# State-space, attention and dilated-convolution blocks over a batch of images

A Trainium2 kernel in raw Bass, and a series of changes to it. Each change is traced through the code, then its result is given.

The kernel carries eight samples of 256 channels by 1024 positions through a multi-scale state-space block, an attention block, a dilated-convolution block and a second attention block, the first read from a group norm of `xin` and the rest normalized from `xr`. Each of the five engines runs its own stream over the batch: sync issues the DMAs, the tensor engine writes matmuls into the eight-bank tensor `PS`, scalar and vector evacuate it, and gpsimd helps to combine the results in SBUF. Attention handles each group of four heads and half of the queries as one of four phases, finding row maxima for a phase, turning them with a transpose and feeding them back as two extra contraction rows. Semaphores wrapped in `Signal` order the work on the samples: a wait for count `k` of sample `b` asks for `b * self.per + k`.

## The inputs

The reference program's inputs, by name, type and shape:

~~~text
x: float32 [8, 256, 32, 32]
L0_conv_in_w: float32 [256, 256]
L0_conv_in_b: float32 [256]
L0_conv_c1_w: float32 [128, 128]
L0_conv_c1_b: float32 [128]
L0_conv_c2_w: float32 [128, 128, 2, 2]
L0_conv_c2_b: float32 [128]
L0_conv_c3_w: float32 [128, 128, 2, 2]
L0_conv_c3_b: float32 [128]
L0_conv_out_w: float32 [256, 128]
L0_conv_out_b: float32 [256]
L0_conv_xw1: float32 [40, 128]
L0_conv_dtw1: float32 [128, 8]
L0_conv_dtb1: float32 [128]
L0_conv_Al1: float32 [128, 16]
L0_conv_Dv1: float32 [128]
L0_conv_g1: float32 [128]
L0_conv_be1: float32 [128]
L0_conv_xw2: float32 [40, 128]
L0_conv_dtw2: float32 [128, 8]
L0_conv_dtb2: float32 [128]
L0_conv_Al2: float32 [128, 16]
L0_conv_Dv2: float32 [128]
L0_conv_g2: float32 [128]
L0_conv_be2: float32 [128]
L0_conv_xw3: float32 [40, 128]
L0_conv_dtw3: float32 [128, 8]
L0_conv_dtb3: float32 [128]
L0_conv_Al3: float32 [128, 16]
L0_conv_Dv3: float32 [128]
L0_conv_g3: float32 [128]
L0_conv_be3: float32 [128]
L1_conv_qkv_w: float32 [768, 256]
L1_conv_qkv_b: float32 [768]
L1_conv_proj_w: float32 [256, 256]
L1_conv_proj_b: float32 [256]
L2_conv_wdw: float32 [4, 64, 1, 3, 3]
L2_conv_bdw: float32 [4, 64]
L2_conv_gdw: float32 [4, 64]
L2_conv_bedw: float32 [4, 64]
L2_conv_mdw: float32 [4, 64]
L2_conv_vdw: float32 [4, 64]
L2_conv_ws: float32 [4, 4, 1, 1]
L2_conv_bs: float32 [4]
L2_conv_gs: float32 [4]
L2_conv_bes: float32 [4]
L2_conv_ms: float32 [4]
L2_conv_vs: float32 [4]
L2_conv_wo: float32 [256, 256, 1, 1]
L2_conv_bo: float32 [256]
L2_conv_go: float32 [256]
L2_conv_beo: float32 [256]
L2_conv_mo: float32 [256]
L2_conv_vo: float32 [256]
L3_conv_w_qkv: float32 [256, 768]
L3_conv_b_qkv: float32 [768]
L3_conv_w_out: float32 [256, 256]
L3_conv_b_out: float32 [256]
L3_conv_gamma1: float32 [256]
L3_conv_beta1: float32 [256]
L3_conv_gamma2: float32 [256]
L3_conv_beta2: float32 [256]
~~~

## The kernel

This version passes the check below. Parts that the changes do not touch are left out, as marked.

~~~python
from contextlib import ExitStack
import concourse.bass as bass
from concourse import mybir
F32 = mybir.dt.float32
F32R = mybir.dt.float32r
ACT = mybir.ActivationFunctionType
ALU = mybir.AluOpType
AX = mybir.AxisListType
P = 128
B, C, HH, WW = 8, 256, 32, 32
L = HH * WW
CT = C // P
N = 512
NC = L // N
HEADS, DH = 8, 32
GH = 4
GROUPS = HEADS // GH
KT = L // P
D_IN, NST, R_DT = 128, 16, 8
DPG = P // NST
SG = D_IN // DPG
L2, L3 = L // 4, L // 16
W3 = L2 + L3
COLS = 2 * L + W3
PASS_AT = (0, L, 2 * L)
PASS_W = (L, L, W3)
SUM_LATE = 6
SUM_AFTER_NORM = 8
Y_AT, MEAN_AT, CENTER_AT, SQUARE_AT, VAR_AT, ROOT_AT, SCALE_AT = 3, 5, 4, 5, 7, 7, 8
RATES = (1, 6, 12, 18)
TAPS = [(1, 1)] + [(y, x) for y in range(3) for x in range(3) if (y, x) != (1, 1)]
SCALE = float(DH) ** -0.5
PHASES = GROUPS * NC
HALF_ROWS = (5, 4, 4, 4, 5, 5, 5, 0)
TURN_AT = 7
AHEAD = 3
NORM_AT = 4
PHASE_ROWS = sum(HALF_ROWS) // NC
POOL_SUMS = (0, 1, 2, 3, 5, 6)
DVE_SUMS = (0, 1, 2, 3, 4, 5, 6)
SMALL_U = 1.0 / 128
WSEC = [("in_w", 2 * 256), ("c1", 128), ("c2", 4 * 128), ("c3", 4 * 128),
        ("xb", 3 * 128), ("xc", 3 * 128), ("out", 256),
        ("qkv1", 2 * 768), ("proj1", 2 * 256), ("wo", 2 * 256), ("qkv3", 2 * 768), ("out3", 2 * 256)]
WOFF, WTOT = {}, 0
for _n, _w in WSEC:
    WOFF[_n] = WTOT
    WTOT += _w
VSEC = [("in_b", 2), ("c1_b", 1), ("c2_b", 1), ("c3_b", 1), ("out_b", 2), ("dtb", 3), ("Dv", 3),
        ("g", 3), ("be", 3), ("Al", 3 * SG), ("qkv_b1", 6), ("proj_b", 2),
        ("bn_b", 6), ("bn_g", 6), ("bn_be", 6), ("bn_m", 6), ("bn_v", 6), ("wdw", 18), ("ws", 8),
        ("qkv_b3", 6), ("out3_b", 2), ("gamma1", 2), ("beta1", 2), ("gamma2", 2), ("beta2", 2)]
VOFF, VTOT = {}, 0
# ... lines 54 to 57 left out
    def __init__(self, sem, per):
        self.sem, self.per = sem, per
    def __call__(self, b, k):
        return self.sem, b * self.per + k
def build(nc, x, wpack, vpack, w8, out):
    with ExitStack() as ctx:
        sb = lambda name, shape, dt=F32: ctx.enter_context(nc.sbuf_tensor(name, shape, dt))
        def sig(name, per):
            return Signal(ctx.enter_context(nc.semaphore(name)), per)
        sem = lambda name: ctx.enter_context(nc.semaphore(name))
# ... lines 68 to 70 left out
        W = sb("W", [P, WTOT])
        V = sb("V", [P, VTOT])
# ... lines 73 to 80 left out
        e8 = sb("e8", [P, DPG])
        ysel = sb("ysel", [P, 4, 32])
        sel = sb("sel", [P, 8, P], F32R)
        DW = sb("DW", [P, 2, 9, P])
        MX = sb("MX", [P, 2, 256])
        Aneg = sb("Aneg", [P, 3 * SG])
        binv = sb("binv", [P, 6])
        bbias = sb("bbias", [P, 6])
        bes = sb("bes", [P, 3])
        eps = sb("eps", [P, 1])
        mhalf = sb("mhalf", [P, 1])
        small = sb("small", [P, 64])
        st = small[:, 0:24].rearrange("p (t c s) -> p t c s", t=2, c=2)
        msum = small[:, 24:26]
        dev = small[:, 46:54].rearrange("p (t q) -> p t q", t=2)
        dd = small[:, 54:62].rearrange("p (t q) -> p t q", t=2)
        m2 = small[:, 30:32]
        lnv = small[:, 32:34]
        rs = small[:, 34:36]
        sh = small[:, 36:38]
        tmp6 = small[:, 40:46]
        PS = ctx.enter_context(nc.psum_tensor("PS", [P, 8, N], F32))
        with ExitStack() as over:
            so = lambda name, shape, dt=F32: over.enter_context(nc.sbuf_tensor(name, shape, dt))
# ... lines 105 to 112 left out
        with ExitStack() as over:
            so = lambda name, shape, dt=F32: over.enter_context(nc.sbuf_tensor(name, shape, dt))
            QS = so("QS", [98, NC, HEADS, N], F32R)
            KS = so("KS", [98, HEADS, L], F32R)
            piece = so("piece", [P, 2, 2, L], F32R)
            Vt = so("Vt", [P, KT, C])
            PT = so("PT", [P, 3, GH, N])
            oT = so("oT", [P, CT, L])
            lr = so("lr", [P, 2, N])
            mx = so("mx", [P, NC, PHASE_ROWS])
            mboth = so("mboth", [P, PHASE_ROWS])
            nm = so("nm", [PHASE_ROWS, 2, P], F32R)
        with ExitStack() as over:
            so = lambda name, shape, dt=F32: over.enter_context(nc.sbuf_tensor(name, shape, dt))
            br = so("br", [P, 2, L])
            zm = so("zm", [P, 2, L])
            rl = so("rl", [P, 4, N])
        acc = piece.rearrange("p a b n -> p (a b n)").bitcast(F32).rearrange("p (s j n) -> p s j n", s=2, j=GH)
        pair = lambda a, e: lambda ps: (work[:, a, :], yv[:, e, :])[ps % 2][:, 0:PASS_W[ps]]
# ... lines 132 to 192 left out
        s_ps, p_sb = sig("s_ps", 128), sig("p_sb", 128)
        pv_ps, den_ln, den_rc = sig("pv_ps", 64), sig("den_ln", 8), sig("den_rc", 8)
        o_raw, o_sb = sig("o_raw", 8), sig("o_sb", 8)
        cm_ps, cm_d, cm_sq, cv_ps = sig("cm_ps", 4), sig("cm_d", 8), sig("cm_sq", 8), sig("cv_ps", 4)
        cv_ln, cv_rs, cn_n, cn_xa, cn_xb = sig("cv_ln", 4), sig("cv_rs", 4), sig("cn_n", 8), sig("cn_xa", 4), sig("cn_xb", 4)
        x3n = sig("x3n", 2)
        dw_ps, dw_sb, mix_ps, mix_sb = sig("dw_ps", 4), sig("dw_sb", 4), sig("mix_ps", 4), sig("mix_sb", 4)
        wo_sb = sig("wo_sb", 4)
        NLOAD = 16 * 7
        NBUILT = 21
        NPREP = 38
        def norm_job(k):
            return [(L, yv[:, 0, :], xg[:, 1, :], 0, 0), (L, yv[:, 1, :], xg[:, 1, :], 0, 0),
                    (W3, yv[:, 2, 0:W3], work[:, 2, 0:W3], 6, 4),
                    (W3, yv[:, 2, N:N + W3], work[:, 3, 0:W3], 7, 5)][k]
        by_chunk = lambda t: t.rearrange("p (c n) -> p c n", c=NC)
        out_v = out.rearrange("b (t p) n -> b p t n", p=P)
        x_v = x.rearrange("b (t p) n -> b p t n", p=P)
        block = ctx.enter_context(nc.Block())
        @block.sync
        def _(sp):
            sp.dma_start(xin[:, :, :], x_v[0]).then_inc(xin_here.sem, 16)
            sp.dma_start(V[:, :], vpack).then_inc(xr_free.sem, 16)
            sp.dma_start(W8[:, :, :, :], w8).then_inc(loaded, 16)
            cuts = [0, WOFF["c1"], WOFF["xb"], WOFF["qkv1"], WOFF["wo"], WOFF["qkv3"], WTOT]
            for a, e in zip(cuts, cuts[1:]):
                sp.dma_start(W[:, a:e], wpack[:, a:e]).then_inc(loaded, 16)
            def attention(b, a):
                for g in range(GROUPS):
                    n = 4 * a + 2 * g
                    def queries(j):
                        for blk, part in enumerate((0, 1, 0)):
                            sp.dma_start(QS[32 * blk:32 * blk + 32, :, GH * g + j, :].bitcast(F32),
                                         by_chunk(piece[32 * j:32 * j + 32, 0, part, :]).bitcast(F32)).then_inc(stackedq[g][j].sem, 16)
                    sp.wait_ge(*qk_rest(b, n + 1))
                    for j in range(AHEAD):
                        queries(j)
                    sp.wait_ge(*qk_rest(b, n + 2))
                    for j in range(GH):
                        for blk, part in enumerate((0, 0, 1)):
                            sp.dma_start(KS[32 * blk:32 * blk + 32, GH * g + j, :].bitcast(F32),
                                         piece[32 * j:32 * j + 32, 1, part, :].bitcast(F32)).then_inc(stackedk[g][j].sem, 16)
                        if j + AHEAD < GH:
                            queries(j + AHEAD)
                for ph in range(PHASES):
                    g, c = divmod(ph, NC)
                    sp.wait_ge(*nm_rest(b, PHASES * a + ph + 1))
                    for part in range(2):
                        sp.dma_start(QS[96 + part:97 + part, c, GH * g:GH * g + GH, :].bitcast(F32),
                                     nm[:, part, :].bitcast(F32)).then_inc(nm_in.sem, 16)
            def sample(b, last):
                sp.wait_ge(*x_new(b, 4))
                if not last:
                    sp.dma_start(xin[:, :, :], x_v[b + 1]).then_inc(xin_here.sem, 16)
                else:
                    sp.dma_start(xin[0:1, 0, 0:N], x_v[b][0:1, 0, 0:N]).then_inc(xin_here.sem, 16)
                attention(b, 0)
                attention(b, 1)
                sp.wait_ge(*x_new(b, 16))
                sp.dma_start(out_v[b], xr[:, :, :]).then_inc(xr_free.sem, 16)
            for b in range(B - 1):
                sample(b, False)
            sample(B - 1, True)
            sp.wait_ge(*xr_free(B - 1, 32))
        @block.gpsimd
        def _(pool):
            nb = [0]
            def step_(ins):
                nb[0] += 1
                ins.then_inc(built, 1)
                pool.wait_ge(built, nb[0])
# ... lines 264 to 279 left out
                step_(pool.tensor_copy(ysel[:, i, 8 * i:8 * i + 8], e8[:, :]))
            step_(pool.memset(sel32[:, :, :], 0.0))
            for base in (0, -64):
                s4 = sel32[:, :, :].rearrange("p g (d n) -> p g d n", n=NST)
                step_(pool.affine_select(out=s4, in_=s4, compare_op=ALU.not_equal, fill=1.0, base=base,
                                         pattern=[[-8, 8], [-1, 8], [0, NST]], channel_multiplier=1))
            step_(pool.memset(mean128[:, :], 1.0 / 128))
            step_(pool.memset(mean256[:, :], 1.0 / 256))
            step_(pool.memset(ones32[:, :], 1.0))
            step_(pool.memset(eps[:, :], 1e-5))
            step_(pool.memset(mhalf[:, :], -0.5))
            def sample(b):
                def rests(ps):
                    at, w = PASS_AT[ps], PASS_W[ps]
                    pool.wait_ge(*(sp_qu(b, 2) if ps == 0 else stepx(b, 2)))
                    pool.wait_ge(*heads_u(b, 2 * ps + 2))
                    for hh in range(2):
                        if hh == 1:
                            pool.wait_ge(*rests_pool(b, 2 * ps + 1))
                        r, ro = slice(64 * hh, 64 * hh + 64), slice(64 - 64 * hh, 128 - 64 * hh)
                        pool.tensor_tensor(ustk[ro, hh, at:at + w], ux_of(ps)[r, :], ustk[r, hh, at:at + w].bitcast(F32),
                                           ALU.subtract).then_inc(rests_pool.sem, 1)
                for ps in range(2):
                    at, w = PASS_AT[ps], PASS_W[ps]
                    tu, qu = work[:, ps % 2, 0:w], work[:, 10, 0:w]
                    pool.wait_ge(*sp_q(b, ps + 1))
                    pool.tensor_tensor(qu, qu, tu, ALU.mult).then_inc(sp_qu.sem, 1)
                    if ps >= 1:
                        rests(ps - 1)
                    if ps >= 1:
                        pool.wait_ge(*rests_pool(b, 2 * ps))
                    pool.wait_ge(*step(b, ps + 1))
                    pool.wait_ge(*f1_sb(b, 2))
                    pool.tensor_tensor(ux_of(ps), dl_of(ps), f1[:, :], ALU.mult).then_inc(stepx.sem, 1)
                rests(1)
                pool.wait_ge(*rests_pool(b, 4))
                for n in range(3 * SG):
                    ps, at = n // SG, PASS_AT[n // SG]
                    if n >= 6:
                        pool.wait_ge(*y_ps(b, (n - 6) // 4 + 1))
                    if n == 0:
                        pool.wait_ge(*crep_sb(b, 3))
                    slot = work[:, 6 + n % 6, :]
                    h = work[:, 4 + n % 2, :]
                    if ps < 2:
                        pool.wait_ge(*scanned(b, n + 1))
                        pool.tensor_tensor(slot, h, Crep[:, at:at + L], ALU.mult).then_inc(hC_sb.sem, 1)
                    else:
                        pool.wait_ge(*scanned(b, 32 + 4 * (n - 32) + 4))
                        two = lambda t: t.rearrange("p (d w) -> p d w", d=2)[:, :, 0:W3]
                        pool.tensor_tensor(two(slot), two(h), Crep[:, None, at:at + W3].broadcast_to((P, 2, W3)),
                                           ALU.mult).then_inc(hC_sb.sem, 1)
                pool.wait_ge(*x_new(b, 4))
                one = ones32[96:98, 0:1].broadcast_to((2, HEADS * L))
                pool.tensor_tensor(KS[96:98, :, :].rearrange("p h n -> p (h n)"), one, one,
                                   ALU.mult).then_inc(ones_in.sem, 1)
                for a in range(2):
                    for j in range(GH):
                        pool.wait_ge(*stackedq[1][j](b, (a + 1) * 48))
                        pool.wait_ge(*stackedk[1][j](b, (a + 1) * 48))
                    for ph in range(PHASES - 1):
                        if ph == 2:
                            pool.wait_ge(*pv_ps(b, (PHASES * a + 1) * KT))
                        for k in range(1, len(POOL_SUMS)):
                            i, total = key_step(a, ph, POOL_SUMS[k]), acc[:, ph % 2, :, :]
                            first = PT[:, key_step(a, ph, 0) % 3, :, :] if k == 1 else total
                            if k > 1:
                                pool.wait_ge(*sum_pool(b, pool_sums(a, ph, k - 1)))
                            pool.wait_ge(*p_sb(b, 2 * i + 2))
                            pool.tensor_tensor(total, first, PT[:, i % 3, :, :], ALU.add).then_inc(sum_pool.sem, 1)
                pool.wait_ge(*x_new(b, 16))
            for b in range(B):
                sample(b)
        @block.scalar
        def _(act):
            act.preload_act_table_set("natural_log_exp_and_others")
            act.wait_ge(loaded, NLOAD)
            act.wait_ge(xr_free.sem, 16)
            act.wait_ge(built, NBUILT)
            act.activation(Aneg[:, :], v("Al", 0, 3 * SG), ACT.Exp).then_inc(logged, 1)
            act.activation(tmp6, v("bn_v", 0, 6), ACT.Ln, bias=eps[:, :]).then_inc(logged, 1)
            act.wait_ge(logged, 2)
            act.activation(tmp6, tmp6, ACT.Exp, scale=-0.5).then_inc(logged, 1)
            def group_norm(b, s, X):
                act.wait_ge(*gn_gv(b, s + 1))
                act.activation(lnv, PS[:, 6, 0:2], ACT.Ln, scale=4.0 / L, bias=eps[:, :]).then_inc(gn_ln.sem, 1)
                act.wait_ge(*gn_ln(b, s + 1))
                act.activation(rs, lnv, ACT.Exp, scale=-0.5).then_inc(gn_rs.sem, 1)
                act.wait_ge(*gn_rs(b, s + 1))
                act.wait_ge(*gn_sh(b, s + 1))
                act.activation(xg[:, 1, :], X[:, 1, :], ACT.Identity, scale=rs[:, 1:2],
                               bias=sh[:, 1:2]).then_inc(gn_xb.sem, 1)
            def block0(b):
# ... lines 373 to 376 left out
                def head_of_input(ps):
                    at, w = PASS_AT[ps], PASS_W[ps]
                    act.wait_ge(*stepx(b, ps + 1))
                    for hh in range(2):
                        r = slice(64 * hh, 64 * hh + 64)
                        act.activation(ustk[r, hh, at:at + w], ux_of(ps)[r, :], ACT.Copy).then_inc(heads_u.sem, 1)
                for ps in range(3):
                    at, w = PASS_AT[ps], PASS_W[ps]
                    tu, tl = work[:, ps % 2, 0:w], work[:, 2 + ps % 2, 0:w]
                    act.wait_ge(*pre_ps(b, ps + 1))
                    if ps == 2:
                        act.wait_ge(*step(b, 1))
                    if ps < 2:
                        src = PS[:, (0, 6)[ps]:(0, 6)[ps] + 2, :].rearrange("p a n -> p (a n)")
                        act.activation(tu, src, ACT.Abs, bias=v("dtb", ps)).then_inc(sp_abs.sem, 1)
                    else:
                        act.activation(tu[:, 0:L2], PS[:, 4, 0:L2], ACT.Abs, bias=v("dtb", 1)).then_inc(sp_abs.sem, 1)
                        act.activation(tu[:, L2:W3], PS[:, 4, L2:W3], ACT.Abs, bias=v("dtb", 2)).then_inc(sp_abs.sem, 1)
                    for a_, e_, bias in (((0, w, v("dtb", ps)),) if ps < 2 else ((0, L2, v("dtb", 1)), (L2, W3, v("dtb", 2)))):
                        if ps < 2:
                            act.activation(work[:, 4 + ps, :], src, ACT.Relu, bias=bias).then_inc(sp_pos.sem, 1)
                        else:
                            act.activation(work[:, 4, a_:e_], PS[:, 4, a_:e_], ACT.Relu, bias=bias).then_inc(sp_pos.sem, 1)
                    if ps == 0:
                        act.wait_ge(*f2_ps(b, 1))
                        act.activation(f23[:, 0:L2], PS[:, 4, 0:L2], ACT.Identity, bias=v("c2_b")).then_inc(f2_sb.sem, 1)
                    act.wait_ge(*sp_abs(b, (1, 2, 4)[ps]))
                    act.activation(tu, tu, ACT.Exp, scale=-1.0).then_inc(sp_exp.sem, 1)
                    act.wait_ge(*sp_exp(b, ps + 1))
                    if ps == 2:
# ... lines 407 to 414 left out
                    act.activation(work[:, 9, 0:w], tu, ACT.Identity, bias=1.0).then_inc(sp_one.sem, 1)
                    act.activation(work[:, 10, 0:w], tu, ACT.Identity, scale=1.0 / 3, bias=mhalf[:, :]).then_inc(sp_q.sem, 1)
                    for dst, src_ps, done, bank in ((Brep, brep_ps, brep_sb, (2, 0, 6)), (Crep, crep_ps, crep_sb, (4, 2, 0))):
                        act.wait_ge(*src_ps(b, ps + 1))
                        src = PS[:, bank[ps]:bank[ps] + 2, :].rearrange("p a n -> p (a n)")[:, 0:w]
                        act.activation(dst[:, at:at + w], src, ACT.Copy).then_inc(done.sem, 1)
                    if ps == 1:
                        head_of_input(0)
                act.wait_ge(*z_ps(b, 2))
                act.activation(xg[:, 0, :], PS[:, 2:4, :].rearrange("p a n -> p (a n)"), ACT.Silu,
                               bias=v("in_b", 1)).then_inc(z_sb.sem, 1)
                act.preload_act_table_set("natural_log_exp_and_others")
                head_of_input(1)
                def norm_squares(k):
                    w, ybuf, t, mb, vb = norm_job(k)
                    act.wait_ge(*lm_d(b, k + 1))
                    act.activation(t, ybuf, ACT.Square).then_inc(lm_sq.sem, 1)
# ... lines 432 to 461 left out
            def chan_norm(b, s, X, gamma, beta):
# ... lines 463 to 467 left out
                for c in range(NC):
# ... lines 469 to 471 left out
                    act.wait_ge(*cv_ln(b, n + 1))
                    act.activation(rstd[:, c, :], rstd[:, c, :], ACT.Exp, scale=-0.5).then_inc(cv_rs.sem, 1)
                for c in range(NC):
                    n = NC * s + c
                    act.wait_ge(*cn_n(b, 2 * n + 2))
                    act.activation(X[:, 1, c * N:c * N + N], X[:, 1, c * N:c * N + N], ACT.Identity,
                                   scale=v(gamma, 1), bias=v(beta, 1)).then_inc(cn_xb.sem, 1)
            def attention(b, a):
                bq = ("qkv_b1", "qkv_b3")[a]
                for g in range(GROUPS):
                    for kind in range(2):
                        n = 2 * g + kind
                        act.wait_ge(*qk_ps(b, 4 * a + n + 1))
                        if g == 1:
                            for done in (stackedq, stackedk)[kind][0]:
                                act.wait_ge(*done(b, (a + 1) * 48))
                        src = PS[:, 2 * kind:2 * kind + 2, :].rearrange("p a n -> p (a n)")
                        act.activation(piece[:, kind, 0, :], src, ACT.Identity,
                                       bias=v(bq, 2 * kind + g)).then_inc(qk_head.sem, 1)
                for q in range(2):
                    act.wait_ge(*v_ps(b, 2 * a + q + 1))
                    act.activation(Vt[:, 4 * q:4 * q + 4, :].rearrange("p k c -> p (k c)"),
                                   PS[:, 2 * q:2 * q + 2, :].rearrange("p a n -> p (a n)"), ACT.Copy).then_inc(v_sb.sem, 1)
                def neg_max(ph):
                    n = PHASES * a + ph
                    act.wait_ge(*mt_ps(b, n + 1))
                    if ph >= 1:
                        act.wait_ge(*nm_in(b, 32 * n))
                    act.activation(nm[:, 0, :], PS[0:PHASE_ROWS, 6, 0:P], ACT.Copy, scale=-1.0).then_inc(nm_head.sem, 1)
                def reciprocals(j):
                    act.wait_ge(*pv_ps(b, (j + 1) * KT))
                    act.activation(lr[:, 0, :], PS[:, 1, :], ACT.Ln).then_inc(den_ln.sem, 1)
                    act.wait_ge(*den_ln(b, j + 1))
                    if j % PHASES >= 1:
                        act.wait_ge(*o_raw(b, j))
                    act.activation(lr[:, 1, :], lr[:, 0, :], ACT.Exp, scale=-1.0).then_inc(den_rc.sem, 1)
                neg_max(0)
                for ph in range(PHASES):
                    for kt in range(KT):
                        i = key_step(a, ph, kt)
                        if kt == 0 and ph >= 1:
                            reciprocals(PHASES * a + ph - 1)
                        if i % (PHASES * KT) >= 3:
                            act.wait_ge(*pv_ps(b, i - 2))
                            done = summed(a, *divmod(i % (PHASES * KT) - 3, KT))
                            if done:
                                act.wait_ge(*(sum_pool, sum_dve)[done[0]](b, done[1]))
                        for pr in range(2):
                            act.wait_ge(*s_ps(b, 2 * i + pr + 1))
                            act.activation(PT[:, i % 3, 2 * pr:2 * pr + 2, :], PS[:, 2 + 2 * pr:4 + 2 * pr, :],
                                           ACT.Exp, scale=SCALE).then_inc(p_sb.sem, 1)
                        if kt == TURN_AT and ph < PHASES - 1:
                            neg_max(ph + 1)
                reciprocals(PHASES * a + PHASES - 1)
# ... lines 526 to 536 left out
                        act.activation(zm[:, m, c * N:c * N + N], PS[:, 4 + n, :], ACT.Relu, scale=binv[:, 2 + m:3 + m],
                                       bias=bbias[:, 2 + m:3 + m]).then_inc(mix_sb.sem, 1)
                for m in range(2):
                    for c in range(NC):
                        n = 2 * m + c
                        act.wait_ge(*o_ps(b, 8 + n + 1))
                        act.activation(rl[:, n, :], PS[:, n, :], ACT.Relu, scale=binv[:, 4 + m:5 + m],
                                       bias=bbias[:, 4 + m:5 + m]).then_inc(wo_sb.sem, 1)
            group_norm(0, 0, xin)
            for b in range(B):
                block0(b)
                act.wait_ge(*x_new(b, 4))
                group_norm(b, 1, xr)
                attention(b, 0)
                act.wait_ge(*x_new(b, 8))
                group_norm(b, 2, xr)
                block2(b)
                act.wait_ge(*x_new(b, 12))
                group_norm(b, 3, xr)
# ... lines 556 to 561 left out
        def _(dve):
            dve.wait_ge(loaded, NLOAD)
            dve.wait_ge(xr_free.sem, 16)
            dve.wait_ge(built, NBUILT)
            dve.wait_ge(logged, 3)
            nprep = [0]
            def prep(ins):
                nprep[0] += 1
                ins.then_inc(prepared, 1)
                dve.wait_ge(prepared, nprep[0])
# ... lines 572 to 588 left out
            def stats(X, n):
                t, c = divmod(n, NC)
                dve.bn_stats(st[:, t, c, :], X[:, t, c * N:c * N + N]).then_inc(gn_st.sem, 1)
            def stats_of_new(b, n):
                dve.wait_ge(*x_new(b, n + 1))
                stats(xr, n % 4)
            quarter = st.rearrange("p t c (e k) -> p t (c e) k", e=2)
            def norm_sum(b, s):
                dve.wait_ge(*gn_st(b, 4 * s + 4))
                dve.tensor_reduce(msum, quarter[:, :, :, 1], AX.X, ALU.add).then_inc(gn_sum.sem, 1)
            def norm_squares(b, s):
                dve.wait_ge(*gn_gm(b, s + 1))
# ... lines 601 to 607 left out
                dve.wait_ge(*gn_q(b, s + 1))
                dve.tensor_reduce(m2, dd, AX.X, ALU.add).then_inc(gn_m2.sem, 1)
            def norm_apply(b, s, X):
                dve.wait_ge(*gn_rs(b, s + 1))
                dve.scalar_tensor_tensor(out=sh, in0=PS[:, 7, 0:2], scalar=-1.0, in1=rs, op0=ALU.mult,
                                         op1=ALU.mult).then_inc(gn_sh.sem, 1)
                dve.wait_ge(*gn_sh(b, s + 1))
                dve.tensor_scalar(xg[:, 0, :], X[:, 0, :], rs[:, 0:1], sh[:, 0:1], ALU.mult, ALU.add).then_inc(gn_xa.sem, 1)
            def group_norm(b, s, X):
                norm_sum(b, s)
                norm_squares(b, s)
                norm_apply(b, s, X)
            def block0(b):
# ... lines 621 to 677 left out
                def center(k):
                    w, y, t, mb, vb = norm_job(k)
                    dve.wait_ge(*lm_ps(b, k + 1))
                    src = PS[:, mb:mb + 2, :].rearrange("p a n -> p (a n)") if w > N else PS[:, mb, 0:w]
                    dve.tensor_tensor(y, y, src, ALU.subtract).then_inc(lm_d.sem, 1)
                def scale(k):
                    w, y, t, mb, vb = norm_job(k)
                    dve.wait_ge(*lv_rs(b, k + 1))
                    dve.wait_ge(*lm_d(b, k + 1))
                    dve.tensor_tensor(y, y, t, ALU.mult).then_inc(ln_n.sem, 1)
                nl = [0]
                def chain(ins):
                    nl[0] += 1
                    ins.then_inc(levels.sem, 1)
                    dve.wait_ge(*levels(b, nl[0]))
# ... lines 693 to 762 left out
                def up(fine, coarse, side):
                    fv = fine.rearrange("p (h i w j) -> p h i w j", i=2, w=side, j=2)
                    cv = coarse.rearrange("p (h w) -> p h w", w=side)
                    wide = cv[:, :, :, None].broadcast_to((P, side, side, 2))
                    for i in range(2):
                        chain(dve.tensor_tensor(fv[:, :, i, :, :], fv[:, :, i, :, :], wide, ALU.add))
# ... lines 769 to 771 left out
                dve.wait_ge(*z_sb(b, 1))
                dve.tensor_tensor(work[:, 11, :], y1, xg[:, 0, :], ALU.mult).then_inc(gated.sem, 1)
                for m in range(CT):
                    for c in range(NC):
# ... lines 776 to 800 left out
            def attention(b, a):
                bq = ("qkv_b1", "qkv_b3")[a]
                def rest(g, kind):
                    n = 2 * g + kind
                    dve.wait_ge(*qk_head(b, 4 * a + n + 1))
                    src = PS[:, 2 * kind:2 * kind + 2, :].rearrange("p a n -> p (a n)")
                    dve.scalar_tensor_tensor(out=piece[:, kind, 1, :], in0=src, scalar=v(bq, 2 * kind + g),
                                             in1=piece[:, kind, 0, :].bitcast(F32), op0=ALU.add,
                                             op1=ALU.subtract).then_inc(qk_rest.sem, 1)
                def row_max(n, cc):
                    at = n % PHASE_ROWS
                    dve.wait_ge(*r_ps(b, halves(a, n, cc) + 1))
                    dve.tensor_reduce(mx[:, cc, at:at + 1], PS[:, row_slot(n, cc), :], AX.X,
                                      ALU.max).then_inc(r_max.sem, 1)
                    if at == PHASE_ROWS - 1 and cc == NC - 1:
                        ph = n // PHASE_ROWS
                        dve.wait_ge(*r_max(b, halves(a, n, NC - 1) + 1))
                        if ph > 0:
                            dve.wait_ge(*mt_ps(b, PHASES * a + ph))
                        dve.tensor_tensor(mboth[:, :], mx[:, 0, :], mx[:, 1, :], ALU.max).then_inc(m_both.sem, 1)
                def neg_max(ph):
                    dve.wait_ge(*nm_head(b, PHASES * a + ph + 1))
                    dve.scalar_tensor_tensor(out=nm[:, 1, :], in0=PS[0:PHASE_ROWS, 6, 0:P], scalar=-1.0,
                                             in1=nm[:, 0, :].bitcast(F32), op0=ALU.mult,
                                             op1=ALU.subtract).then_inc(nm_rest.sem, 1)
                def normalize(ph):
                    g, c = divmod(ph, NC)
                    j, cs = PHASES * a + ph, slice(c * N, c * N + N)
                    dve.wait_ge(*den_rc(b, j + 1))
# ... lines 830 to 871 left out
                            between()
                        if n > 0 and first < 12:
                            stats_of_new(b, first + n - 1)
                if first < 12:
                    stats_of_new(b, first + 3)
            dve.wait_ge(*xin_here(0, 16))
            for n in range(CT * NC):
                stats(xin, n)
            group_norm(0, 0, xin)
            for b in range(B):
                block0(b)
                group_norm(b, 1, xr)
                attention(b, 0)
                residual(b, 4, "proj_b")
                group_norm(b, 2, xr)
                for m in range(CT):
                    for c in range(NC):
                        n = 2 * m + c
                        cs = slice(c * N, c * N + N)
# ... lines 891 to 897 left out
                for t in range(CT):
                    dve.wait_ge(*(cn_xa, cn_xb)[t](b, 2))
                    dve.tensor_tensor(xr[:, t, :], xr[:, t, :], xg[:, t, :], ALU.add).then_inc(x3n.sem, 1)
                attention(b, 1)
                dve.wait_ge(*o_sb(b, 8))
# ... lines 903 to 911 left out
        def _(pe):
            pe.wait_ge(loaded, NLOAD)
            pe.wait_ge(built, NBUILT)
            for s in range(3):
                pe.matmul(PS[:, s, 0:P], W8[:, s, 0, :], W8[:, s, 1, :], start=True, stop=True).then_inc(folded, 1)
            pe.wait_ge(prepared, NPREP)
            def norm_means(b, s):
                pe.wait_ge(*gn_sum(b, s + 1))
                pe.matmul(PS[:, 7, 0:2], g8[:, :], msum, start=True, stop=True).then_inc(gn_gm.sem, 1)
            def norm_variances(b, s):
                pe.wait_ge(*gn_m2(b, s + 1))
                pe.matmul(PS[:, 6, 0:2], g8[:, :], m2, start=True, stop=True).then_inc(gn_gv.sem, 1)
            def group_norm(b, s):
                norm_means(b, s)
                norm_variances(b, s)
                pe.wait_ge(*gn_xa(b, s + 1))
                pe.wait_ge(*gn_xb(b, s + 1))
            def linear(bank, w, m, X, c, done):
                for k in range(CT):
                    ins = pe.matmul(PS[:, bank, :], w[:, k, m * P:m * P + P], X[:, k, c * N:c * N + N],
                                    start=(k == 0), stop=(k == CT - 1))
                if done is not None:
                    ins.then_inc(done.sem, 1)
            def block0(b):
# ... lines 936 to 940 left out
                pe.wait_ge(*f1_sb(b, 2))
                def coeff(ps, bank, w, done):
                    if ps < 2:
                        for c in range(NC):
                            ins = pe.matmul(PS[:, bank + c, :], w[:, ps, :], f1[:, c * N:c * N + N], start=True, stop=True)
                    else:
                        pe.matmul(PS[:, bank, 0:L2], w[:, 1, :], f23[:, 0:L2], start=True, stop=True)
                        ins = pe.matmul(PS[:, bank, L2:W3], w[:, 2, :], f23[:, L2:W3], start=True, stop=True)
                    ins.then_inc(done.sem, 1)
# ... lines 950 to 954 left out
                coeff(0, 2, w_xb, brep_ps)
                pe.wait_ge(*f2_sb(b, 1))
                v2 = f23[:, 0:L2].rearrange("p (h i w j) -> p h i w j", i=2, w=WW // 4, j=2)
                for k in range(4):
                    ins = pe.matmul(PS[:, 5, 0:L3], w_c3[:, k, :], v2[:, :, k // 2, :, k % 2], start=(k == 0), stop=(k == 3))
                ins.then_inc(f3_ps.sem, 1)
                coeff(1, 6, Wd, pre_ps)
                pe.wait_ge(*f3_sb(b, 1))
                coeff(0, 4, w_xc, crep_ps)
                pe.wait_ge(*sp_abs(b, 1))
                pe.wait_ge(*sp_pos(b, 1))
                coeff(1, 0, w_xb, brep_ps)
                pe.wait_ge(*brep_sb(b, 1))
                coeff(1, 2, w_xc, crep_ps)
                pe.wait_ge(*crep_sb(b, 1))
                coeff(2, 4, Wd, pre_ps)
                pe.wait_ge(*sp_abs(b, 2))
                pe.wait_ge(*sp_pos(b, 2))
                coeff(2, 6, w_xb, brep_ps)
                pe.wait_ge(*brep_sb(b, 2))
                coeff(2, 0, w_xc, crep_ps)
                def sum_states(q, c):
                    ps = q // 4
                    pe.wait_ge(*hC_sb(b, 4 * q + 4))
                    if q == 4:
                        pe.wait_ge(*y_sb(b, 1))
                    if q == 8:
                        pe.wait_ge(*y_sb(b, 2))
                    for j in range(4):
                        hc = work[:, 6 + (4 * q + j) % 6, :]
                        src = hc[:, c * N:c * N + N] if ps < 2 else hc[:, c * N:c * N + W3]
                        ins = pe.matmul(PS[32 * j:32 * j + 32, c, 0:N if ps < 2 else W3], ysel[:, q % 4, :], src,
                                        start=(q % 4 == 0), stop=(q % 4 == 3), skip_group_check=True)
                    if c == NC - 1:
                        ins.then_inc(y_ps.sem, 1)
# ... lines 990 to 994 left out
                        ins = pe.matmul(PS[:, mb + c, 0:wc], mean128[:, :], ybuf[:, c * N:c * N + wc], start=True, stop=True)
                    ins.then_inc(lm_ps.sem, 1)
                def level_variances(k):
                    w, ybuf, t, mb, vb = norm_job(k)
                    pe.wait_ge(*lm_sq(b, k + 1))
                    for c in range((w + N - 1) // N):
                        wc = min(N, w - c * N)
                        ins = pe.matmul(PS[:, vb + c, 0:wc], mean128[:, :], t[:, c * N:c * N + wc], start=True, stop=True)
                    ins.then_inc(lv_ps.sem, 1)
                pe.wait_ge(*crep_sb(b, 2))
                for c in range(NC):
                    linear(2 + c, w_in, 1, xg, c, z_ps)
                pe.wait_ge(*crep_sb(b, 3))
                pe.wait_ge(*z_sb(b, 1))
                for n in range(3 * SG):
                    ps, at, w = n // SG, PASS_AT[n // SG], PASS_W[n // SG]
                    g = scan_group(n)
                    if n % SG == 0:
                        pe.wait_ge(*rests_in(b, (2, 4, 8)[ps]))
                        pe.wait_ge(*rests_pool(b, (2, 4, 4)[ps]))
                    for kind, (stk, done) in enumerate(((ustk, u_ps), (dstk, d_ps))):
                        slot = (2, 4 + 2 * (n % 2))[kind]
# ... lines 1017 to 1061 left out
            def attention(b, a, X):
                wq, kd = w_qkv[a], 96
                def project_qk(g, kind, c):
                    linear(2 * kind + c, wq, 2 * kind + g, X, c, qk_ps if c == NC - 1 else None)
                def project_v(tt):
                    for k in range(CT):
                        ins = pe.matmul(PS[:, tt // 2, (tt % 2) * C:(tt % 2) * C + C], X[:, k, tt * P:tt * P + P],
                                        wq[:, k, 2 * C:3 * C], start=(k == 0), stop=(k == CT - 1))
                    if tt % 4 == 3:
                        ins.then_inc(v_ps.sem, 1)
                def row_scores(n, cc):
                    ph, j, q = n // PHASE_ROWS, n % PHASE_ROWS // 4, n % 4
                    g, c = divmod(ph, NC)
# ... lines 1075 to 1079 left out
                    if n % PHASE_ROWS >= ahead:
                        pe.wait_ge(*r_max(b, halves(a, n - ahead, cc) + 1))
                    pe.matmul(PS[:, row_slot(n, cc), :], QS[0:kd, c, h, q * P:q * P + P], KS[0:kd, h, cc * N:cc * N + N],
                              start=True, stop=True).then_inc(r_ps.sem, 1)
                def turn_max(ph):
                    pe.wait_ge(*m_both(b, a * PHASES + ph + 1))
                    pe.transpose(PS[0:PHASE_ROWS, 6, 0:P], mboth[:, :], ident[:, :]).then_inc(mt_ps.sem, 1)
                for kind in range(2):
# ... lines 1088 to 1142 left out
                    def next_rows(most):
                        for _ in range(min(most, row[1]) if ph < PHASES - 1 else 0):
                            if row[0] % (NC * PHASE_ROWS) == 0:
                                pe.wait_ge(*nm_rest(b, PHASES * a + ph + 1))
                            row_scores(*divmod(row[0], NC))
                            row[0], row[1] = row[0] + 1, row[1] - 1
# ... lines 1149 to 1170 left out
            def chunk_ready(b, n):
                pe.wait_ge(*cn_xa(b, n + 1))
                pe.wait_ge(*cn_xb(b, n + 1))
# ... lines 1174 to 1195 left out
                for m in range(2):
                    for c in range(NC):
                        pe.wait_ge(*dw_sb(b, 4))
                        linear(4 + 2 * m + c, MX, m, br, c, mix_ps)
                for m in range(2):
                    for c in range(NC):
                        pe.wait_ge(*mix_sb(b, 4))
                        linear(2 * m + c, w_o, m, zm, c, o_ps)
            group_norm(0, 0)
            for b in range(B):
                block0(b)
                group_norm(b, 1)
                attention(b, 0, xg)
                pe.wait_ge(*o_sb(b, 4))
                project(b, 0, oT)
                group_norm(b, 2)
                block2(b)
                group_norm(b, 3)
                chan_norm(b, 0, xg)
# ... lines 1215 to 1221 left out
                pe.wait_ge(*x_new(b, 16))
def row_slot(n, cc):
    return (4 + 2 * (n % 2) if n < PHASE_ROWS else 6) + cc
def halves(a, n, cc):
    return (a * PHASES * PHASE_ROWS + n) * NC + cc
def key_step(a, ph, kt):
    return (PHASES * a + ph) * KT + kt
def pool_sums(a, ph, k):
    return ((PHASES - 1) * a + ph) * (len(POOL_SUMS) - 1) + k
def dve_sums(a, k):
    return (len(DVE_SUMS) - 1) * a + k
def summed(a, ph, kt):
    sums = POOL_SUMS if ph < PHASES - 1 else DVE_SUMS
    if kt not in sums:
        return None
    k = max(1, sums.index(kt))
    return (0, pool_sums(a, ph, k)) if ph < PHASES - 1 else (1, dve_sums(a, k))
def scan_group(n):
    i, j = (n % SG) // 4, n % 4
    return 4 * j + i
def sum_at(q):
    return 4 * q + (SUM_AFTER_NORM if q in (4, 8) else SUM_LATE)
def scans(n):
    return n + 1 if n < 32 else 32 + 4 * (n - 32) + 4
# ... lines 1246 to 1256 left out
def kernel(**inputs):
# ... lines 1258 to 1265 left out
    part = {
        "in_w": two(z0("in_w").T), "c1": z0("c1_w").T, "c2": taps(z0("c2_w")), "c3": taps(z0("c3_w")),
        "xb": np.concatenate([np.tile(z0(f"xw{s}")[R_DT:R_DT + NST].T, (1, DPG)) for s in (1, 2, 3)], 1),
        "xc": np.concatenate([np.tile(z0(f"xw{s}")[R_DT + NST:].T, (1, DPG)) for s in (1, 2, 3)], 1),
# ... lines 1270 to 1275 left out
    def bn(n_dw, n_s, n_o):
        return np.concatenate([col(z2(n_dw).reshape(-1)), col(np.repeat(z2(n_s), C // 4)), col(z2(n_o))], 1)
# ... lines 1278 to 1296 left out
    args = [nc.dram_tensor(n, t.shape, F32, kind="ExternalInput").ap() for n, t in arrays.items()]
    out = nc.dram_tensor("out", (B, C, L), F32, kind="ExternalOutput").ap()
# ... lines 1299 to 1302 left out
~~~

## The check

Each version is built for the chip and then run in the instruction-level simulator with its race detector on. The run must end, and the outputs must be finite and agree with the reference within bounds. A version can fail by a data race (a PSUM bank conflict among them), a semaphore race, a deadlock, NaN or inf, wrong values, a read of memory that it has not written, or a refusal by the build. The simulator fills memory that was never written with NaN and refuses most reads of bytes that still belong to an earlier tile.

## Change 1, to the kernel above

~~~diff
--- before.py
+++ after.py
@@ -39,6 +39,7 @@
 POOL_SUMS = (0, 1, 2, 3, 5, 6)
 DVE_SUMS = (0, 1, 2, 3, 4, 5, 6)
 SMALL_U = 1.0 / 128
+LOWEST = -3.0e38
 WSEC = [("in_w", 2 * 256), ("c1", 128), ("c2", 4 * 128), ("c3", 4 * 128),
         ("xb", 3 * 128), ("xc", 3 * 128), ("out", 256),
         ("qkv1", 2 * 768), ("proj1", 2 * 256), ("wo", 2 * 256), ("qkv3", 2 * 768), ("out3", 2 * 256)]
@@ -87,6 +88,8 @@
         binv = sb("binv", [P, 6])
         bbias = sb("bbias", [P, 6])
         bes = sb("bes", [P, 3])
+        zero = sb("zero", [P, N])
+        ready = sb("ready", [P, 1])
         eps = sb("eps", [P, 1])
         mhalf = sb("mhalf", [P, 1])
         small = sb("small", [P, 64])
@@ -119,7 +122,7 @@
             PT = so("PT", [P, 3, GH, N])
             oT = so("oT", [P, CT, L])
             lr = so("lr", [P, 2, N])
-            mx = so("mx", [P, NC, PHASE_ROWS])
+            mx = so("mx", [P, PHASE_ROWS, NC])
             mboth = so("mboth", [P, PHASE_ROWS])
             nm = so("nm", [PHASE_ROWS, 2, P], F32R)
         with ExitStack() as over:
@@ -199,7 +202,7 @@
         dw_ps, dw_sb, mix_ps, mix_sb = sig("dw_ps", 4), sig("dw_sb", 4), sig("mix_ps", 4), sig("mix_sb", 4)
         wo_sb = sig("wo_sb", 4)
         NLOAD = 16 * 7
-        NBUILT = 21
+        NBUILT = 22
         NPREP = 38
         def norm_job(k):
             return [(L, yv[:, 0, :], xg[:, 1, :], 0, 0), (L, yv[:, 1, :], xg[:, 1, :], 0, 0),
@@ -250,7 +253,7 @@
                 attention(b, 1)
                 sp.wait_ge(*x_new(b, 16))
                 sp.dma_start(out_v[b], xr[:, :, :]).then_inc(xr_free.sem, 16)
-            for b in range(B - 1):
+            with sp.Fori(0, B - 1) as b:
                 sample(b, False)
             sample(B - 1, True)
             sp.wait_ge(*xr_free(B - 1, 32))
@@ -286,6 +289,7 @@
             step_(pool.memset(mean128[:, :], 1.0 / 128))
             step_(pool.memset(mean256[:, :], 1.0 / 256))
             step_(pool.memset(ones32[:, :], 1.0))
+            step_(pool.memset(zero[:, :], 0.0))
             step_(pool.memset(eps[:, :], 1e-5))
             step_(pool.memset(mhalf[:, :], -0.5))
             def sample(b):
@@ -348,7 +352,7 @@
                             pool.wait_ge(*p_sb(b, 2 * i + 2))
                             pool.tensor_tensor(total, first, PT[:, i % 3, :, :], ALU.add).then_inc(sum_pool.sem, 1)
                 pool.wait_ge(*x_new(b, 16))
-            for b in range(B):
+            with pool.Fori(0, B) as b:
                 sample(b)
         @block.scalar
         def _(act):
@@ -543,7 +547,7 @@
                         act.activation(rl[:, n, :], PS[:, n, :], ACT.Relu, scale=binv[:, 4 + m:5 + m],
                                        bias=bbias[:, 4 + m:5 + m]).then_inc(wo_sb.sem, 1)
             group_norm(0, 0, xin)
-            for b in range(B):
+            with act.Fori(0, B) as b:
                 block0(b)
                 act.wait_ge(*x_new(b, 4))
                 group_norm(b, 1, xr)
@@ -810,14 +814,16 @@
                 def row_max(n, cc):
                     at = n % PHASE_ROWS
                     dve.wait_ge(*r_ps(b, halves(a, n, cc) + 1))
-                    dve.tensor_reduce(mx[:, cc, at:at + 1], PS[:, row_slot(n, cc), :], AX.X,
-                                      ALU.max).then_inc(r_max.sem, 1)
+                    dve.memset(ready[:, :], 0.0)
+                    row = PS[:, row_slot(n, cc), :]
+                    dve.tensor_tensor_reduce(out=row, in0=row, in1=zero[:, :], scale=1.0, scalar=LOWEST, op0=ALU.add,
+                                             op1=ALU.max, accum_out=mx[:, at, cc:cc + 1]).then_inc(r_max.sem, 1)
                     if at == PHASE_ROWS - 1 and cc == NC - 1:
                         ph = n // PHASE_ROWS
                         dve.wait_ge(*r_max(b, halves(a, n, NC - 1) + 1))
                         if ph > 0:
                             dve.wait_ge(*mt_ps(b, PHASES * a + ph))
-                        dve.tensor_tensor(mboth[:, :], mx[:, 0, :], mx[:, 1, :], ALU.max).then_inc(m_both.sem, 1)
+                        dve.tensor_reduce(mboth[:, :], mx[:, :, :], AX.X, ALU.max).then_inc(m_both.sem, 1)
                 def neg_max(ph):
                     dve.wait_ge(*nm_head(b, PHASES * a + ph + 1))
                     dve.scalar_tensor_tensor(out=nm[:, 1, :], in0=PS[0:PHASE_ROWS, 6, 0:P], scalar=-1.0,
@@ -878,7 +884,7 @@
             for n in range(CT * NC):
                 stats(xin, n)
             group_norm(0, 0, xin)
-            for b in range(B):
+            with dve.Fori(0, B) as b:
                 block0(b)
                 group_norm(b, 1, xr)
                 attention(b, 0)
@@ -1202,7 +1208,7 @@
                         pe.wait_ge(*mix_sb(b, 4))
                         linear(2 * m + c, w_o, m, zm, c, o_ps)
             group_norm(0, 0)
-            for b in range(B):
+            with pe.Fori(0, B) as b:
                 block0(b)
                 group_norm(b, 1)
                 attention(b, 0, xg)
~~~

The change runs the batch loop of all five engines as a `Fori`, reorders `mx` to [row, half], and computes each row maximum with an in-place `tensor_tensor_reduce` against a new `zero` tile, preceded by a memset of `ready`. Two things are to be checked: whether every wait and slice that uses `b` holds for a runtime index, and whether `r_max` orders the write-back into `PS` before `pe` reuses the slot.

`__call__` returns `self.sem, b * self.per + k`, one multiply and one add, so a runtime `b` gives the thresholds that an integer gives. `sp.Fori(0, B - 1)` runs `b` from 0 to 6, `x_v[b + 1]` reaches 7, and `sample(B - 1, True)` covers the last sample. This place holds.

Write-back and accumulator belong to one `tensor_tensor_reduce`, which increments `r_max` on completion. The tensor engine's wait on `r_max(b, halves(a, n - ahead, cc) + 1)` before its matmul, which covered the old read, now covers the write into `PS`.

`dve.memset(ready[:, :], 0.0)` carries no increment. For sample 0, half (0, 0) waits for `r_ps` 1 and writes `ready`; half (0, 1) waits for `r_ps` 2 and writes it again. `r_ps` counts matmuls, and row 0 lies below `ahead`, so its matmuls wait on no `r_max`. Program order does not help: the Trainium skill's page "VectorE: DVE Perf Modes" says the drain between ops is no visibility fence. The two writes of `ready` race. Both store 0.0, so the value is the same in either order.

Verdict: it fails with a data race.

Result: the version failed with a data race.

~~~text
RaceCondition: Single-core race (core 0)
WRITE(ready) without proper synchronization with prior op WRITE(ready) which is DVE instruction #275, but this WRITE is only synchronized with DVE instructions through #273.
Prior Instruction I-3423 : DVE Memset wait:S[r_ps]>=R[DVE_tmp_3420] out=[dt.float32@ready_set:[[1, 128], [1, 1]]] mode=Const constant=0 
Current Instruction I-3428 : DVE Memset wait:S[r_ps]>=R[DVE_tmp_3425] out=[dt.float32@ready_set:[[1, 128], [1, 1]]] mode=Const constant=0 
~~~

## Change 2, to the kernel above

~~~diff
--- before.py
+++ after.py
@@ -119,7 +119,7 @@
             PT = so("PT", [P, 3, GH, N])
             oT = so("oT", [P, CT, L])
             lr = so("lr", [P, 2, N])
-            mx = so("mx", [P, NC, PHASE_ROWS])
+            mx = so("mx", [P, PHASE_ROWS, NC])
             mboth = so("mboth", [P, PHASE_ROWS])
             nm = so("nm", [PHASE_ROWS, 2, P], F32R)
         with ExitStack() as over:
@@ -348,7 +348,7 @@
                             pool.wait_ge(*p_sb(b, 2 * i + 2))
                             pool.tensor_tensor(total, first, PT[:, i % 3, :, :], ALU.add).then_inc(sum_pool.sem, 1)
                 pool.wait_ge(*x_new(b, 16))
-            for b in range(B):
+            with pool.Fori(0, B) as b:
                 sample(b)
         @block.scalar
         def _(act):
@@ -543,7 +543,7 @@
                         act.activation(rl[:, n, :], PS[:, n, :], ACT.Relu, scale=binv[:, 4 + m:5 + m],
                                        bias=bbias[:, 4 + m:5 + m]).then_inc(wo_sb.sem, 1)
             group_norm(0, 0, xin)
-            for b in range(B):
+            with act.Fori(0, B) as b:
                 block0(b)
                 act.wait_ge(*x_new(b, 4))
                 group_norm(b, 1, xr)
@@ -810,14 +810,14 @@
                 def row_max(n, cc):
                     at = n % PHASE_ROWS
                     dve.wait_ge(*r_ps(b, halves(a, n, cc) + 1))
-                    dve.tensor_reduce(mx[:, cc, at:at + 1], PS[:, row_slot(n, cc), :], AX.X,
+                    dve.tensor_reduce(mx[:, at, cc:cc + 1], PS[:, row_slot(n, cc), :], AX.X,
                                       ALU.max).then_inc(r_max.sem, 1)
                     if at == PHASE_ROWS - 1 and cc == NC - 1:
                         ph = n // PHASE_ROWS
                         dve.wait_ge(*r_max(b, halves(a, n, NC - 1) + 1))
                         if ph > 0:
                             dve.wait_ge(*mt_ps(b, PHASES * a + ph))
-                        dve.tensor_tensor(mboth[:, :], mx[:, 0, :], mx[:, 1, :], ALU.max).then_inc(m_both.sem, 1)
+                        dve.tensor_reduce(mboth[:, :], mx[:, :, :], AX.X, ALU.max).then_inc(m_both.sem, 1)
                 def neg_max(ph):
                     dve.wait_ge(*nm_head(b, PHASES * a + ph + 1))
                     dve.scalar_tensor_tensor(out=nm[:, 1, :], in0=PS[0:PHASE_ROWS, 6, 0:P], scalar=-1.0,
@@ -878,7 +878,7 @@
             for n in range(CT * NC):
                 stats(xin, n)
             group_norm(0, 0, xin)
-            for b in range(B):
+            with dve.Fori(0, B) as b:
                 block0(b)
                 group_norm(b, 1, xr)
                 attention(b, 0)
@@ -1202,7 +1202,7 @@
                         pe.wait_ge(*mix_sb(b, 4))
                         linear(2 * m + c, w_o, m, zm, c, o_ps)
             group_norm(0, 0)
-            for b in range(B):
+            with pe.Fori(0, B) as b:
                 block0(b)
                 group_norm(b, 1)
                 attention(b, 0, xg)
~~~

The change runs the batch loop as a `Fori` on every engine except sync, reorders `mx` to [row, half], and forms `mboth` with one `tensor_reduce` over the halves. Two things are to be checked: whether the `mboth` reduction takes both halves of each row after their `r_max` increments, and whether the waits computed from a runtime `b` match the counts of the unrolled sync stream.

`mx` is now 16 rows by 2 halves, and `row_max` writes `mx[:, at, cc:cc + 1]`, so the innermost axis that `AX.X` reduces holds the two halves of one row and `mboth` receives 16 values. The reduction stands behind `r_max(b, halves(a, n, NC - 1) + 1)`. For `a` = 0 and `n` = 15 that is 15 * 2 + 1 + 1 = 32, and 16 rows of 2 halves give exactly 32 increments. The next phase cannot overwrite `mx` early: before that phase's first row the tensor engine waits on `nm_rest`, which follows `nm_head`, `mt_ps` and `m_both`. Both halves are taken complete.

Thresholds come from `b * self.per + k`, which a register evaluates to the same number as a Python integer. `Fori(0, B)` gives 0 to 7; sync runs `range(B - 1)`, 0 to 6, then `sample(B - 1, True)` with 7, so both kinds of stream make eight passes. For `nm_in`, sync adds two DMAs of 16 per phase, and scalar asks for `32 * n`. The DMA slices `x_v[b + 1]` and `out_v[b]` stay on the unrolled stream. The counts match.

Verdict: it passes the check.

Result: the version passed the check.

## Change 3, on top of change 2

~~~diff
--- before.py
+++ after.py
@@ -39,6 +39,7 @@
 POOL_SUMS = (0, 1, 2, 3, 5, 6)
 DVE_SUMS = (0, 1, 2, 3, 4, 5, 6)
 SMALL_U = 1.0 / 128
+LOWEST = -3.0e38
 WSEC = [("in_w", 2 * 256), ("c1", 128), ("c2", 4 * 128), ("c3", 4 * 128),
         ("xb", 3 * 128), ("xc", 3 * 128), ("out", 256),
         ("qkv1", 2 * 768), ("proj1", 2 * 256), ("wo", 2 * 256), ("qkv3", 2 * 768), ("out3", 2 * 256)]
@@ -87,6 +88,8 @@
         binv = sb("binv", [P, 6])
         bbias = sb("bbias", [P, 6])
         bes = sb("bes", [P, 3])
+        zero = sb("zero", [P, N])
+        ready = sb("ready", [P, 1])
         eps = sb("eps", [P, 1])
         mhalf = sb("mhalf", [P, 1])
         small = sb("small", [P, 64])
@@ -199,7 +202,7 @@
         dw_ps, dw_sb, mix_ps, mix_sb = sig("dw_ps", 4), sig("dw_sb", 4), sig("mix_ps", 4), sig("mix_sb", 4)
         wo_sb = sig("wo_sb", 4)
         NLOAD = 16 * 7
-        NBUILT = 21
+        NBUILT = 22
         NPREP = 38
         def norm_job(k):
             return [(L, yv[:, 0, :], xg[:, 1, :], 0, 0), (L, yv[:, 1, :], xg[:, 1, :], 0, 0),
@@ -250,7 +253,7 @@
                 attention(b, 1)
                 sp.wait_ge(*x_new(b, 16))
                 sp.dma_start(out_v[b], xr[:, :, :]).then_inc(xr_free.sem, 16)
-            for b in range(B - 1):
+            with sp.Fori(0, B - 1) as b:
                 sample(b, False)
             sample(B - 1, True)
             sp.wait_ge(*xr_free(B - 1, 32))
@@ -286,6 +289,7 @@
             step_(pool.memset(mean128[:, :], 1.0 / 128))
             step_(pool.memset(mean256[:, :], 1.0 / 256))
             step_(pool.memset(ones32[:, :], 1.0))
+            step_(pool.memset(zero[:, :], 0.0))
             step_(pool.memset(eps[:, :], 1e-5))
             step_(pool.memset(mhalf[:, :], -0.5))
             def sample(b):
@@ -810,8 +814,10 @@
                 def row_max(n, cc):
                     at = n % PHASE_ROWS
                     dve.wait_ge(*r_ps(b, halves(a, n, cc) + 1))
-                    dve.tensor_reduce(mx[:, at, cc:cc + 1], PS[:, row_slot(n, cc), :], AX.X,
-                                      ALU.max).then_inc(r_max.sem, 1)
+                    dve.memset(ready[:, :], 0.0)
+                    row = PS[:, row_slot(n, cc), :]
+                    dve.tensor_tensor_reduce(out=row, in0=row, in1=zero[:, :], scale=1.0, scalar=LOWEST, op0=ALU.add,
+                                             op1=ALU.max, accum_out=mx[:, at, cc:cc + 1]).then_inc(r_max.sem, 1)
                     if at == PHASE_ROWS - 1 and cc == NC - 1:
                         ph = n // PHASE_ROWS
                         dve.wait_ge(*r_max(b, halves(a, n, NC - 1) + 1))
@@ -878,7 +884,7 @@
             for n in range(CT * NC):
                 stats(xin, n)
             group_norm(0, 0, xin)
-            with dve.Fori(0, B) as b:
+            for b in range(B):
                 block0(b)
                 group_norm(b, 1, xr)
                 attention(b, 0)
@@ -1202,7 +1208,7 @@
                         pe.wait_ge(*mix_sb(b, 4))
                         linear(2 * m + c, w_o, m, zm, c, o_ps)
             group_norm(0, 0)
-            with pe.Fori(0, B) as b:
+            for b in range(B):
                 block0(b)
                 group_norm(b, 1)
                 attention(b, 0, xg)
~~~

The change computes each row maximum with an in-place `tensor_tensor_reduce` against a new `zero` tile after a memset of `ready`, moves sync to a `Fori`, and unrolls the batch loops of vector and tensor. Two things are to be checked: whether `r_max` orders the write into `PS` and `mx` before their next users, and whether looped and unrolled engines agree on every semaphore count for each `b`.

One `tensor_tensor_reduce` writes both the `PS` row and `mx[:, at, cc:cc + 1]`, and its completion adds 1 to `r_max`. The tensor engine waits on `r_max(b, halves(a, n - ahead, cc) + 1)` before reusing a slot, and the `mboth` reduction of the first phase waits for 32, the count of 16 rows by 2 halves. `PS` and `mx` are ordered.

Looped sync, scalar and gpsimd and unrolled vector and tensor all form thresholds as `b * self.per + k`; sync covers 0 to 6 and then 7, the others 0 to 7. Those counts agree, and `NBUILT` rises by the one `step_` that fills `zero`.

The memset of `ready` has no `then_inc`. At `b` = 0, `a` = 0 the first half waits for `r_ps` 1 and clears `ready`; the second waits for `r_ps` 2 and clears it again. Those two matmuls belong to row 0, below `ahead`, so neither waits on `r_max`, and `r_ps` 2 says nothing about the earlier memset. The Trainium skill's page "VectorE: DVE Perf Modes" says that the drain between ops is no data-visibility fence, so issue order alone does not supply one. `ready` is written twice unordered, a data race, though a chip would store 0.0 either way.

Verdict: it fails with a data race.

Result: the version failed with a data race.

~~~text
RaceCondition: Single-core race (core 0)
WRITE(ready) without proper synchronization with prior op WRITE(ready) which is DVE instruction #275, but this WRITE is only synchronized with DVE instructions through #273.
Prior Instruction I-3042 : DVE Memset wait:S[r_ps]>=1 out=[dt.float32@ready_set:[[1, 128], [1, 1]]] mode=Const constant=0 
Current Instruction I-3045 : DVE Memset wait:S[r_ps]>=2 out=[dt.float32@ready_set:[[1, 128], [1, 1]]] mode=Const constant=0 
~~~

## Change 4, to the kernel above

~~~diff
--- before.py
+++ after.py
@@ -961,18 +961,18 @@
                 coeff(1, 6, Wd, pre_ps)
                 pe.wait_ge(*f3_sb(b, 1))
                 coeff(0, 4, w_xc, crep_ps)
-                pe.wait_ge(*sp_abs(b, 1))
-                pe.wait_ge(*sp_pos(b, 1))
-                coeff(1, 0, w_xb, brep_ps)
                 pe.wait_ge(*brep_sb(b, 1))
-                coeff(1, 2, w_xc, crep_ps)
+                coeff(1, 2, w_xb, brep_ps)
                 pe.wait_ge(*crep_sb(b, 1))
-                coeff(2, 4, Wd, pre_ps)
-                pe.wait_ge(*sp_abs(b, 2))
-                pe.wait_ge(*sp_pos(b, 2))
-                coeff(2, 6, w_xb, brep_ps)
+                coeff(1, 4, w_xc, crep_ps)
+                pe.wait_ge(*rests_in(b, 2))
+                coeff(2, 0, Wd, pre_ps)
+                coeff(2, 1, w_xb, brep_ps)
                 pe.wait_ge(*brep_sb(b, 2))
-                coeff(2, 0, w_xc, crep_ps)
+                for c in range(NC):
+                    linear(2 + c, w_in, 1, xg, c, z_ps)
+                pe.wait_ge(*crep_sb(b, 2))
+                coeff(2, 4, w_xc, crep_ps)
                 def sum_states(q, c):
                     ps = q // 4
                     pe.wait_ge(*hC_sb(b, 4 * q + 4))
@@ -1001,9 +1001,6 @@
                         wc = min(N, w - c * N)
                         ins = pe.matmul(PS[:, vb + c, 0:wc], mean128[:, :], t[:, c * N:c * N + wc], start=True, stop=True)
                     ins.then_inc(lv_ps.sem, 1)
-                pe.wait_ge(*crep_sb(b, 2))
-                for c in range(NC):
-                    linear(2 + c, w_in, 1, xg, c, z_ps)
                 pe.wait_ge(*crep_sb(b, 3))
                 pe.wait_ge(*z_sb(b, 1))
                 for n in range(3 * SG):
~~~

The change reassigns the `PS` banks of the later `coeff` calls on the tensor engine, replaces the `sp_abs` and `sp_pos` waits with one on `rests_in(b, 2)`, and issues the `z_ps` projections earlier. Two things are to be checked: whether the scalar engine reads each `pre_ps`, `brep_ps` and `crep_ps` result from the bank `coeff` writes, and whether the remaining waits are reachable and protect every reused bank.

Scalar's copy loop is untouched: it reads Brep from banks `(2, 0, 6)` and Crep from `(4, 2, 0)` by pass, two banks each in passes 0 and 1. The tensor engine now writes pass 1 with `coeff(1, 2, w_xb, brep_ps)` and `coeff(1, 4, w_xc, crep_ps)`. So `brep_ps` 2 releases scalar to read banks 0 and 1 while the result lies in 2 and 3. The banks disagree.

After `crep_sb(b, 1)`, which pass 0's Crep copy satisfies, the tensor engine waits on `rests_in(b, 2)`, the count its scan loop uses for pass 0, and `coeff(2, 0, Wd, pre_ps)` writes bank 0. `brep_sb(b, 2)` would report pass 1's Brep copy finished, but that wait stands after the first two pass-2 calls. Scalar's read of bank 0 and this matmul are unordered, and the Trainium skill's page "PSUM — Partial Sum Buffer" makes such an overlap a hardware error.

The `z_ps` projections hold a second fault: they write banks 2 and 3 before `crep_sb(b, 2)`, while scalar reads those banks for pass 1's Crep. They are issued after `coeff(2, 0, Wd, pre_ps)`, so bank 0 is met first; the wrong values would show in the outputs.

Verdict: it fails with a data race.

Result: the version failed with a data race.

~~~text
PsumBankConflict: PSUM bank conflict (core 0): PE WRITE(PS) and the earlier Activation READ(PS) both use PSUM bank 0, partitions 0-31, and nothing orders them: the earlier instruction is Activation instruction #25 and engine PE is only synchronized with Activation instructions through #18. Two engines may not access one 2048-byte PSUM bank within the same 32-partition quadrant at the same time, reads included and whether or not their bytes overlap (here partitions 0-127 on Activation and 0-127 on PE): the bank is one single-ported RAM per partition and the hardware does not arbitrate. On trn2 the NEFF runs to completion and NRT reports TRAINIUM_NC_ERROR_TYPE_PSUM_COLLISION (NRT_EXEC_COMPLETED_WITH_ERR, code 1004), a colliding read can return corrupted data and a colliding Activation or DVE write is mostly dropped; measured for every pairing of a PE write, an Activation read or write and a DVE read or write in one block, clean across quadrants and across banks. Order the two with a semaphore wait, or put them on different banks. (neuron-cc's scheduler fences such pairs, in a pass concourse does not run; Tile serializes the accesses to each PSUM bank.)
[cut]
~~~
